# A change to a kernel

A Trainium2 kernel in Tile. Each change is traced through the code before it is run; then its result is given, and at the end why.

## The inputs

From the reference program:

~~~python
kernel_name = 'mk_gnn_resnorm_d1_gnn_r8_bc10ac'
def setup_inputs(seed: int=0):
    np.random.seed(seed)
    _w = jnp.asarray
    def _rec_inputs():
        import jax
        import jax.numpy as jnp
        _gk = jax.random.key(seed)
        x = -0.0008691 + 1 * jax.random.normal(jax.random.fold_in(_gk, 1), (6250, 128), jnp.float32)
        src = jax.random.randint(jax.random.fold_in(_gk, 2), (100000,), 0, 6250, jnp.int32)
        dst = jax.random.randint(jax.random.fold_in(_gk, 3), (100000,), 0, 6250, jnp.int32)
        _o = jnp.argsort(dst, stable=True)
        src = src[_o]
        dst = dst[_o]
        edge_type_2 = jax.random.randint(jax.random.fold_in(_gk, 12), (100000,), 0, 2, jnp.int32)
        return (x, src, dst, edge_type_2)
    x, src, dst, edge_type_2 = _rec_inputs()
    def _L0_gnn_setup():
        import jax, jax.numpy as jnp
        import numpy as np
        IN_DIM = 128
        OUT_DIM = 128
        N_NODES = 1250
        N_EDGES = 80000
        key = jax.random.key(seed)
        ks = jax.random.split(key, 9)
        X = jax.random.normal(ks[0], (N_NODES, IN_DIM), dtype=jnp.float32)
        edge_index = jax.random.randint(ks[1], (2, N_EDGES), 0, N_NODES, dtype=jnp.int64)
        edge_types = jax.random.randint(ks[2], (N_EDGES,), 0, 2, dtype=jnp.int64)
        s = 1.0 / np.sqrt(IN_DIM)
        W_data = jax.random.uniform(ks[3], (OUT_DIM, IN_DIM), minval=-s, maxval=s, dtype=jnp.float32)
        b_data = jax.random.uniform(ks[4], (OUT_DIM,), minval=-s, maxval=s, dtype=jnp.float32)
        W_control = jax.random.uniform(ks[5], (OUT_DIM, IN_DIM), minval=-s, maxval=s, dtype=jnp.float32)
        b_control = jax.random.uniform(ks[6], (OUT_DIM,), minval=-s, maxval=s, dtype=jnp.float32)
        W_self = jax.random.uniform(ks[7], (OUT_DIM, IN_DIM), minval=-s, maxval=s, dtype=jnp.float32)
        b_self = jax.random.uniform(ks[8], (OUT_DIM,), minval=-s, maxval=s, dtype=jnp.float32)
        return {'X': X, 'edge_index': edge_index, 'edge_types': edge_types, 'W_data': W_data, 'b_data': b_data, 'W_control': W_control, 'b_control': b_control, 'W_self': W_self, 'b_self': b_self}
    _L0_gnn_all = _L0_gnn_setup()
    _L0_gnn_in = {k: v for k, v in _L0_gnn_all.items() if k in ('W_data', 'b_data', 'W_control', 'b_control', 'W_self', 'b_self')}
    del _L0_gnn_all
    return {'x': x, 'src': src, 'dst': dst, 'edge_type_2': edge_type_2, 'L0_gnn_W_data': _L0_gnn_in['W_data'], 'L0_gnn_b_data': _L0_gnn_in['b_data'], 'L0_gnn_W_control': _L0_gnn_in['W_control'], 'L0_gnn_b_control': _L0_gnn_in['b_control'], 'L0_gnn_W_self': _L0_gnn_in['W_self'], 'L0_gnn_b_self': _L0_gnn_in['b_self']}
~~~

## The kernel

This version passes the check below. Parts that the changes do not touch are left out, as marked.

~~~python
from contextlib import ExitStack
from math import prod
import concourse.bass as bass
import concourse.tile as tile
from concourse import mybir
from concourse.bass import ds
from concourse.masks import make_identity
from concourse._compat import with_exitstack
F32 = mybir.dt.float32
BF16 = mybir.dt.bfloat16
I32 = mybir.dt.int32
AF = mybir.ActivationFunctionType
ALU = mybir.AluOpType
AX = mybir.AxisListType
SP = mybir.EngineType.SP
ACT = mybir.EngineType.Activation
PSUM = bass.MemoryType.PSUM
DRAM = bass.MemoryType.DRAM
P = 128
D = 128
D3 = 3 * D
N = 6250
E = 100000
NB = 49
NP = NB * P
EPS = 1e-05
BAD = 1e6
WN = 160
KT = 21
WIN = KT * P
GROUPS = [1, 2] + [4] * 8
NW = sum(GROUPS)
R = 32
W4 = WN - P
NT = 2 * NB
NS = 25
LIST = 64
EL = 6
BASE = 128.0
NGB = -(-(N - NW * WN) // P)
GT = [-(-(min(P, N - NW * WN - P * i) * 17) // P) + 1 for i in range(NGB)]
NBD = -(-(NW + NGB) // 16) * 16
RH = 4
RL = E // (125 * RH)
class Buf:
    def __init__(self, plan, pool, shape, dtype, name, bufs=1, room=None):
        self.pool, self.shape, self.dtype, self.name, self.bufs, self.room = (
            pool, shape, dtype, name, bufs, room)
        plan.rings.setdefault(name, []).append(self)
        self.users, self.keys, self.tile = [], {}, None
    @property
    def t(self):
        if self.tile is None:
            if self.room is None:
                self.tile = self.pool.tile(self.shape, self.dtype, name=self.name, bufs=self.bufs)
            else:
                p, *dims = self.shape
                t = self.pool.tile([p, self.room], self.dtype, name=self.name, bufs=self.bufs)
                names = "abcd"[: len(dims)]
                sizes = dict(zip(names, dims))
                self.tile = t[:, : prod(dims)].rearrange(
                    f"p ({' '.join(names)}) -> p {' '.join(names)}", **sizes)
        return self.tile
class Op:
    __slots__ = ("alts", "due", "lat", "deps", "after", "left", "ready", "start", "end", "out",
                 "index", "engine")
    def __init__(self, alts, due, lat):
        self.alts, self.due, self.lat = alts, due, lat
        self.deps, self.after, self.out = [], [], []
class Plan:
    SEM = 0.12
    OTHER = 0.5
    def __init__(self):
        self.ops, self.rings = [], {}
    def add(self, engine, dur, fn, due, r=(), w=(), lat=0.0):
        alts = engine if isinstance(engine, list) else [(engine, dur, fn)]
        op = Op(alts, due, lat)
        op.index = len(self.ops)
        self.ops.append(op)
        deps = set()
        for items, writes in ((r, False), (w, True)):
            for item in items:
                b, key = item if isinstance(item, tuple) else (item, None)
                for k, (ws, rs) in b.keys.items():
                    if key is None or k is None or k == key:
                        deps.update(ws)
                        if writes:
                            deps.update(rs)
                if writes and key is None:
                    b.keys = {}
                ws, rs = b.keys.setdefault(key, ([], []))
                if writes:
                    b.keys[key] = ([op], [])
                else:
                    rs.append(op)
                if not b.users or b.users[-1] is not op:
                    b.users.append(op)
        deps.discard(op)
        op.deps = list(deps)
        return op
    def since(self, op, engine):
        return op.ready + (0.0 if op.alts[0][0] == engine else self.OTHER)
    def run(self):
# ... lines 104 to 123 left out
        def offer(op):
            for e, _, _ in op.alts:
                lists.setdefault(e, []).append(op)
                free.setdefault(e, 0.0)
# ... lines 128 to 132 left out
        while len(order) < n:
            best = None
            for e, cand in lists.items():
# ... lines 136 to 142 left out
                if best is None or (t0, op.due) < best[:2]:
                    best = (t0, op.due, e, op)
            if best is None:
                raise ValueError(self.stuck())
            t0, _, e, op = best
            dur, fn = next((d, f) for a, d, f in op.alts if a == e)
            op.start, op.end, op.engine = t0, t0 + dur, e
            free[e] = op.end
            for a, _, _ in op.alts:
                lists[a].remove(op)
            order.append((t0, len(order), op, fn))
            for o in op.out:
                if op in o.deps:
                    same = op.lat == 0 and all(a == e for a, _, _ in o.alts)
                    o.ready = max(o.ready, op.end + (0.0 if same else op.lat + self.SEM))
                    o.left -= 1
                if op in o.after:
                    o.ready = max(o.ready, op.start)
                    o.left -= 1
                if not o.left:
# ... lines 163 to 169 left out
        done = lambda o: o.left == -1 or hasattr(o, "start")
# ... lines 171 to 181 left out
def split(n, parts):
    return [n // parts + (i < n % parts) for i in range(parts)]
@with_exitstack
def kernel_body(ctx, tc, x, xt, edges, w, bias, out):
    nc = tc.nc
    const = ctx.enter_context(tc.tile_pool(name="const", bufs=1))
    total = const.tile([1, 1], I32, name="total")
    with ExitStack() as main:
        sums_over_windows(main, tc, x, xt, edges, w, bias, out, total)
    matched = nc.values_load(total[0:1, 0:1])
    with tc.If(matched != E), ExitStack() as rest:
        sums_over_all(rest, tc, x, xt, edges, w, bias, out)
def dve(cols, rate=1.04):
    return 0.07 + cols * rate / 1000
def act(cols):
    return 0.055 + cols / 1200
def sums_over_windows(ctx, tc, x, xt, edges, w, bias, out, total):
    nc = tc.nc
    V, A, G, T, S = nc.vector, nc.scalar, nc.gpsimd, nc.tensor, nc.sync
    dram = ctx.enter_context(tc.tile_pool(name="dram", bufs=1, space=DRAM))
    const = ctx.enter_context(tc.tile_pool(name="consts", bufs=1))
    work = ctx.enter_context(tc.tile_pool(name="work", bufs=2))
    ps = ctx.enter_context(tc.tile_pool(name="ps", bufs=1, space=PSUM))
    ctx.enter_context(tc.manual_schedule())
    plan = Plan()
    add = plan.add
    table = dram.tile([NT * P, D3], BF16, name="table")
    packed = dram.tile([len(GROUPS), 2, P, NT], BF16, name="packed")
    def B(pool, shape, dtype, name, bufs=1, room=None):
        return Buf(plan, pool, shape, dtype, name, bufs, room)
    def C(shape, dtype, name):
        return Buf(plan, const, shape, dtype, name, 1)
    T0 = 36.0
    TW = 13.0
    LAT = 0.15
    r0 = C([125, RH, 1], I32, "r0")
    add("SP", 0.1, lambda: S.dma_start(
        r0.t, edges.rearrange("(p h k) c -> p h (k c)", p=125, h=RH)[:, :, 1:2]), -10.0, w=[r0],
        lat=4.0)
    w_sb = C([D, D3], F32, "w_sb")
    b1 = C([1, D3], F32, "b1")
    add("ACT", 0.1, lambda: A.dma_start(w_sb.t, w), 0.0, [], [w_sb], lat=2.5)
    add("ACT", 0.1, lambda: A.dma_start(b1.t, bias), 0.0, [], [b1], lat=2.5)
    iota_f = C([P, P], F32, "iota_f")
    add("POOL", 0.4, lambda: G.iota(iota_f.t, pattern=[[1, P]], base=0, channel_multiplier=0,
                                    allow_small_or_imprecise_dtypes=True), 0.0, w=[iota_f])
    pid = C([P, 1], F32, "pid")
    add("POOL", 0.2, lambda: G.iota(pid.t, pattern=[[0, 1]], base=0, channel_multiplier=1,
                                    allow_small_or_imprecise_dtypes=True), 0.0, w=[pid])
    def vec(due, cols, fn, r, w, rate=1.04):
        return add("DVE", dve(cols, rate), fn, due, r, w)
    bound_f = C([P, NBD], F32, "bound_f")
# ... lines 234 to 253 left out
    iota1_b = C([P, WN], BF16, "iota1_b")
# ... lines 255 to 279 left out
    vec(1.5, P, lambda: V.tensor_scalar_mul(minus.t, ident.t, -1.0), [ident], [minus])
    wbase = C([P, NW], I32, "wbase")
    add("POOL", 0.2, lambda: G.iota(wbase.t, pattern=[[WN, NW]], base=-1, channel_multiplier=0),
        0.3, w=[wbase])
    one3 = C([P, P], BF16, "one3")
    vec(0.3, P, lambda: V.memset(one3.t, 0.0), [], [one3], 0.3)
    for i in range(3):
        vec(0.3, P, lambda i=i: V.memset(one3.t[R * i : R * i + 1, :], 1.0), [], [one3], 0.3)
    counts = C([P, len(GROUPS) + NGB], F32, "counts")
    low = lambda: B(ps, [P, 512], F32, "vt", 1)
    begun = C([125, RH, NBD], F32, "begun")
    r0f = C([125, RH], F32, "r0f")
    vec(0.3, 1, lambda: V.tensor_copy(r0f.t, r0.t[:, :, 0]), [r0], [r0f])
    sh0 = [125, RH, NBD]
    vec(0.3, RH * NBD, lambda: V.tensor_tensor(
        begun.t, bound_f.t[:125, None, :].to_broadcast(sh0), r0f.t[:, :, None].to_broadcast(sh0),
        op=ALU.is_gt), [r0f, bound_f], [begun])
    row_ps = low()
    def count_rows():
        for h in range(RH):
            T.matmul(row_ps.t[:NBD, 0:1], begun.t[:, h, :], ones.t[:125], start=h == 0,
                     stop=h == RH - 1)
# ... lines 302 to 311 left out
        in_offset=bass.IndirectOffsetOnAxis(ap=row_i.t[:, 0:1], axis=0)),
# ... lines 313 to 329 left out
    for a, b, top in tops:
        vec(0.9, b - a, lambda a=a, b=b, top=top: V.tensor_scalar_min(
            first.t[:, a:b], first_ps.t[:1, a:b], float(top)), [first_ps], [(first, a)])
    def load_edges(b, n, out_, due, buf, key, engine):
        def fn():
            eng, typ = (S, SP) if engine == "SP" else (A, ACT)
            if b:
                at = nc.values_load(
                    first.t[0:1, b : b + 1], engines=(typ,), min_val=0, max_val=E - n,
                    skip_runtime_bounds_check_because="it counts edges and is held to E - n")
                src = edges[ds(at, n), :]
            else:
                src = edges[:n, :]
            eng.dma_start(out_(), src.rearrange("(p k) c -> p k c", k=n // P))
        add(engine, 1.0 if b else 0.1, fn, due, [first] if b else [], [(buf, key)], lat=2.0)
    left = C([1, D3], F32, "left")
    mid = C([1, D3], BF16, "mid")
    brows = C([P, D3], BF16, "brows")
    vec(0.2, D3, lambda: V.memset(brows.t, 0.0), [], [brows], 0.3)
    add("ACT", 0.4, lambda: A.copy(brows.t[:1], b1.t), 0.5, [b1], [brows])
    vec(0.5, D3, lambda: V.tensor_sub(left.t, b1.t, brows.t[:1]), [b1, brows], [left])
    add("ACT", 0.4, lambda: A.copy(mid.t, left.t), 0.5, [left], [mid])
    vec(0.5, D3, lambda: V.tensor_sub(brows.t[2 * R : 2 * R + 1], left.t, mid.t), [left, mid],
        [(brows, 2)])
    add("ACT", 0.4, lambda: A.copy(brows.t[R : R + 1], mid.t), 0.6, [mid], [(brows, 1)])
    evict = lambda o, src, cols, due, r, w, lat=0.0: add(
        [("ACT", act(cols), lambda: A.copy(o(), src())),
         ("DVE", dve(cols), lambda: V.tensor_copy(o(), src()))], None, None, due, r, w, lat)
    copy = lambda o, src, cols, due, r, w: add(
        [("ACT", 0.1 + cols / 1000, lambda: A.copy(o(), src())),
         ("DVE", 0.11 + cols * 0.00104, lambda: V.tensor_copy(o(), src()))], None, None, due, r, w)
    m3 = C([P, NT, D3], BF16, "m3")
    tv = table.rearrange("(b p) c -> p b c", p=P)
    table_b = Buf(plan, None, None, None, "table_b")
    packed_b = Buf(plan, None, None, None, "packed_b")
    CH = 4
    XC = 4 * WN
    MS = 1.3
    DQ = 10
    chunks = {}
    m3_key = lambda g: [(m3, (min(g, NS - 1), i)) for i in range(3)]
    for q in range(NS):
        bs = range(2 * q, min(2 * q + 2, NB))
        nb = len(bs)
        c = 2 * q // CH
        due = 4.0 + MS * q
        if c not in chunks:
            n = min(CH, NB - c * CH) * P
            chunks[c] = xa = B(work, [D, n], F32, "xc", 3, XC)
            e = ("ACT", A) if c % 2 else ("SP", S)
            add(e[0], 0.1, lambda xa=xa, c=c, n=n, e=e: e[1].dma_start(
                xa.t, xt[:, c * CH * P : c * CH * P + n]), due - 4, [], [xa], lat=3.0)
        xa = chunks[c]
        mp = B(ps, [P, 512], F32, "g", 3)
        for i, b in enumerate(bs):
            def product(i=i, b=b, c=c, xa=xa, mp=mp, q=q):
                o = mp.t[:, 256 * i : 256 * i + 256]
                at = (b - c * CH) * P
                T.matmul(o, xa.t[:, at : at + P], w_sb.t[:, : 2 * D], start=i == 0, stop=False,
                         skip_group_check=True)
                T.matmul(o, one3.t, brows.t[:, : 2 * D], start=False, stop=q < DQ,
                         skip_group_check=True)
            add("PE", 0.58, product, due, [xa, w_sb, one3, brows], [mp])
        ts = slice(4 * q, 4 * q + 2 * nb)
        n = 2 * nb * D
        pv3 = lambda mp=mp, nb=nb: mp.t[:, : 2 * nb * D].rearrange("p (t f) -> p t f", f=D)
        mv3 = lambda i, ts=ts: m3.t[:, ts, i * D : (i + 1) * D]
        if q < DQ:
# ... lines 398 to 400 left out
            add("DVE", dve(n), lambda pv3=pv3, mv3=mv3, r1=r1: V.tensor_sub(r1.t, pv3(), mv3(0)),
                due + 1.2, [mp, (m3, (q, 0))], [r1])
            add("ACT", act(n), lambda mv3=mv3, r1=r1: A.copy(mv3(1), r1.t), due + 1.8, [r1],
                [(m3, (q, 1))])
            add("DVE", dve(n), lambda mv3=mv3, r1=r1: V.tensor_sub(mv3(2), r1.t, mv3(1)),
                due + 2.4, [r1, (m3, (q, 1))], [(m3, (q, 2))])
        for i in range(3 if q >= DQ else 0):
            d = due + 0.6 + 1.2 * i
            evict(lambda mv3=mv3, i=i: mv3(i), pv3, n, d, [mp], [(m3, (q, i))])
            if i < 2:
                def less_(mp=mp, ts=ts, i=i, nb=nb):
                    for h in range(nb):
                        T.matmul(mp.t[:, 256 * h : 256 * h + 256], minus.t,
                                 m3.t[:, ts.start + 2 * h : ts.start + 2 * h + 2,
                                      i * D : (i + 1) * D],
                                 start=False, stop=i == 1, skip_group_check=True)
                add("PE", 0.11 * nb, less_, d + 0.6, [minus, (m3, (q, i))], [mp])
        e = ("ACT", A) if q % 2 else ("SP", S)
        add(e[0], 0.1, lambda ts=ts, e=e: e[1].dma_start(tv[:, ts, :], m3.t[:, ts, :]), due + 8,
            m3_key(q), [(table_b, q)], lat=3.5)
    def own(o, lhs, n):
        qs = [(j, min(R, n - R * j)) for j in range(-(-n // R))]
        for j, m in qs:
            T.matmul(o(j, m), lhs(j, m), w_sb.t[:, 2 * D :], start=False, stop=False,
                     skip_group_check=True)
        for j, m in qs:
            T.matmul(o(j, m), one3.t[:, :m], brows.t[:, 2 * D :], start=False, stop=False,
                     skip_group_check=True)
    def close(tag, n0, step, rows, sums_a, block, due):
        nw = len(sums_a)
        nb = nw + bool(block)
        m0 = rows
        xr = B(work, [P, nb, D], F32, "xr" + tag, 2, (5 if tag == "" else 1) * D)
        h = xr
        pick = lambda ap: ap[n0 : n0 + nw * step, :].rearrange("(b p) f -> p b f", p=step)[:m0]
        late = m3_key(6)
        add("SP", 0.1, lambda: S.dma_start(xr.t[:m0, :nw, :], pick(x)), due - 20, late,
            [(xr, ("x", k)) for k in range(nw)], lat=2.5)
        mb = R * len(block)
        if block:
            xb = B(work, [D, len(block), W4], F32, "xb", 2, 4 * W4)
            for j, (at, _) in enumerate(block):
                add("SP", 0.1, lambda at=at, j=j: S.dma_start(
                    xr.t[R * j : R * j + R, nw, :], x[at : at + R, :]), due - 20, late,
                    [(xr, ("x", nw + j))], lat=2.5)
                add("SP", 0.1, lambda at=at, j=j: S.dma_start(
                    xb.t[:, j, :], xt[:, at : at + R]), due - 20, late, [(xb, j)], lat=2.5)
            f = low()
            def mms():
                o = lambda j, m: f.t[R * j : R * j + R, :D]
                for j, (_, bs) in enumerate(block):
                    T.matmul(o(j, R), fold.t, bs.t, start=True, stop=False, skip_group_check=True)
                own(o, lambda j, m: xb.t[:, j, :], mb)
            add("PE", 0.6, mms, due, [xb, w_sb, one3, brows, fold] + [b for _, b in block], [f])
        mv = B(work, [P, nb, 2], F32, "mv" + tag, 2, 10)
        for k in range(nb):
            if k < nw:
                a, da = sums_a[k]
                m = m0
                s = B(work, [P, D], F32, "s", 3)
                add("ACT", act(D), lambda a=a, s=s, m=m: A.copy(s.t[:m], a.t[:m, 0:D]), da, [a],
                    [s])
                for c in (1, 2):
                    vec(da, D, lambda a=a, s=s, c=c, m=m: V.tensor_add(
                        s.t[:m], s.t[:m], a.t[:m, c * D : (c + 1) * D]), [a, s], [s])
                keys = [("x", k)]
                got, src = s, lambda s=s, m=m: s.t[:m]
            else:
                da, m = due + 1, mb
                keys = [("x", nw + j) for j in range(len(block))]
                got, src = f, lambda f=f, m=m: f.t[:m, :D]
            vec(da, D, lambda src=src, k=k, m=m: V.scalar_tensor_tensor(
                h.t[:m, k, :], src(), 0.0, xr.t[:m, k, :], op0=ALU.max, op1=ALU.add),
                [got] + [(xr, key) for key in keys], [(h, ("a", k))] + [(h, key) for key in keys])
            st = B(work, [P, 6], F32, "st", 4)
            add("DVE", 0.2, lambda k=k, st=st, m=m: V.bn_stats(st.t[:m], h.t[:m, k, :]), da + 1,
                [(h, ("a", k))], [st])
            add("DVE", 0.1, lambda k=k, st=st, m=m: V.bn_aggr(mv.t[:m, k, :], st.t[:m]), da + 1,
                [st], [(mv, k)])
        v, s0, rr, q, rstd, nm = (B(work, [P, nb], F32, k + tag, 2, 5)
                                  for k in ("v", "s0", "rr", "q", "rstd", "nm"))
        due2 = due + 2
        parts = [(slice(0, nb), m0)] if not block or mb == m0 else [
            (slice(0, nw), m0), (slice(nw, nb), mb)]
        for c, m in parts:
            small = lambda fn, r, w, e="DVE", d=.07: add(e, d, fn, due2, r, w)
            key = c.start
            small(lambda c=c, m=m: V.tensor_scalar_add(v.t[:m, c], mv.t[:m, c, 1], EPS), [mv],
# ... lines 489 to 515 left out
        for j, (at, _) in enumerate(block):
# ... lines 517 to 519 left out
    def ranks(gi, w0, nw, when, step, engines):
# ... lines 521 to 529 left out
        fl = lambda b: b.t.rearrange("p k w d -> p (k w) d")
        f2 = lambda b: b.t.rearrange("p k w -> p (k w)")[:, :, None].to_broadcast([P, n, 2])
        F = lambda name, dt=F32: B(work, [P, KT, nw], dt, name, 1, rm)
        F2 = lambda name: B(work, [P, KT, nw, 2], BF16, name, 1, 2 * rm)
        rel, lows, inside, far, u, pay = (F(k) for k in ("rel", "low", "inside", "far", "u", "pay"))
        cb, lo = F("cb", I32), F("lo", I32)
# ... lines 536 to 570 left out
        for ci in range(4):
            hot, k0, k1 = hots[ci], ks[ci], ks[ci + 1]
            for k in range(k0, k1):
                due = when + 2 + step * k
                vec(due - (2.0 if k else 0.5), nw * NT, lambda k=k, hot=hot, k0=k0: V.tensor_tensor(
# ... lines 576 to 579 left out
                    [st1, iota1_b], [(hot, k)], 0.52)
                def mm(wt, k, start, stop, hot=hot, k0=k0):
                    m = hot.t[:, k - k0].rearrange("p w c -> p (w c)")
                    for j in range(4):
                        T.matmul(acc.t[R * j : R * j + R, : nw * NT], wt.t[:, R * j : R * j + R],
                                 m, start=start, stop=stop, skip_group_check=True)
# ... lines 586 to 607 left out
            for i, f in enumerate((lo1, to1)):
# ... lines 609 to 611 left out
                vec(dc, m * R, lambda tf=tf: tf(V), [hr, f], [(two, i)], 0.52)
            def scatter(k0=k0, k1=k1, two=two, hot=hot):
                for k in range(k0, k1):
                    for i in range(nw):
                        q = 64 * (i % 2)
                        T.matmul(vv()[q : q + 64, i // 2, :],
                                 two.t[:, (k - k0) * nw + i].rearrange("p f r -> p (f r)"),
                                 hot.t[:, k - k0, i, :], start=k == 0 and i < 2, stop=k == KT - 1,
                                 skip_group_check=True)
# ... lines 621 to 625 left out
        def take():
            if both:
                A.copy(vs.t[:, :both], vv()[:, :both])
            if both < nh:
                A.copy(vs.t[:64, both], vv()[:64, both])
        add("ACT", act(nh * NT), take, d2 + 1, [vt], [vs])
        def put():
            if both:
                S.dma_start(packed[gi, :both].rearrange("h p c -> p h c"), vs.t[:, :both])
            if both < nh:
                S.dma_start(packed[gi, both, :64], vs.t[:64, both])
        add("SP", 0.1, put, d2 + 1, [vs], [(packed_b, gi)], lat=2.0)
        to_d = B(work, [P, nw, NS, 2], BF16, "to_d", 2, 4 * NS * 2)
        for t in range(4):
            nx = NS if t < 2 else NS - 1
            for par in range(min(2, nw)):
                pn = (nw + 1 - par) // 2
                copy(lambda t=t, par=par, nx=nx: to_d.t[R * t : R * t + R, par : nw : 2, :nx, :],
                     lambda t=t, par=par, nx=nx, pn=pn:
                     vs.t[par * 64 + R : par * 64 + 2 * R, :pn, t : NT : 4][:, :, :, None]
                     .to_broadcast([R, pn, nx, 2]), pn * nx * 2, d2 + 2, [vs],
                     [(to_d, ("m", t, par))])
        pv = B(work, [P, nw, KT], F32, "pv", 1, rm)
        d3 = d2 + 3
        vec(d3, n, lambda: V.scalar_tensor_tensor(
            pv.t, slot.t.rearrange("p k w -> p w k"), BASE + R - 0.5,
            pay.t.rearrange("p k w -> p w k"), op0=ALU.is_ge, op1=ALU.mult), [slot, pay], [pv])
        m8 = B(work, [P, nw, 8], F32, "m8", 1, 32)
        for i in range(nw):
            vec(d3, KT, lambda i=i: V.max(m8.t[:, i, :], pv.t[:, i, :]), [pv], [(m8, i)])
        fl8 = B(work, [P, nw, 8], F32, "fl8", 1, 32)
        n8 = B(work, [P, nw], F32, "n8", 1, 4)
# ... lines 658 to 663 left out
        def prefix():
            for j in range(4):
                T.matmul(sp_ps.t[R * j : R * j + R, 0:nw], ltri.t[:, R * j : R * j + R], n8b.t,
                         start=True, stop=True, skip_group_check=True)
# ... lines 668 to 671 left out
        s4 = [P, nw, EL, 2]
# ... lines 673 to 691 left out
        def listed():
            for i in range(nw):
                q = 64 * (i % 2)
                o = 8 + 4 * (i // 2)
                for e in range(EL):
                    T.matmul(sp_ps.t[q : q + 64, o : o + 3], hl.t[:, i * EL + e, :],
                             f4.t[:, i, e, :], start=e == 0, stop=e == EL - 1,
                             skip_group_check=True)
        add("PE", 0.03 * nw * EL, listed, d3, [hl, f4], [sp_ps])
        ls = B(work, [P, nh, 3], F32, "ls", 1, 6)
        at = B(work, [P, nh], I32, "at", 1, 2)
# ... lines 703 to 709 left out
        for par in range(min(2, nw)):
# ... lines 711 to 748 left out
        return to_d, gls
    def sums(gi, w0, nw, placed):
        to_d, gls = placed
        xc = B(work, [D, nw * WN], F32, "xc", 3, XC)
# ... lines 753 to 755 left out
        for i in range(nw):
# ... lines 757 to 766 left out
                add("DVE", dve(half * NT, 0.26), lambda sp=sp, rs=rs: V.tensor_scalar(
                    sp.t[:, rs], sp.t[:, rs], pid1.t, None, op0=ALU.is_equal), due - 4 + q,
                    [sp, pid1], [sp])
# ... lines 770 to 779 left out
            for g in range(NS):
# ... lines 781 to 783 left out
                def stage1(g=g, gp=gp, sp=sp, last=last):
                    for t in range(2 if last else 4):
                        T.matmul(gp.t[R * t : R * t + R, :D3], sp.t[:, :, 4 * g + t],
                                 m3.t[:, 4 * g + t, :], start=True, stop=True)
# ... lines 788 to 796 left out
                def stage2(g=g, gs=gs, a=a, hot2=hot2, last=last):
                    for j in range(4):
                        T.matmul(a.t[R * j : R * j + R, :D3], hot2.t[:, g, R * j : R * j + R],
                                 gs.t, start=g == 0, stop=False, skip_group_check=True)
                    for c in range(3):
                        T.matmul(a.t[R * c : R * c + R, D3:], hot2.t[:, g, P:],
                                 gs.t[:, c * D : (c + 1) * D], start=False, stop=last,
                                 skip_group_check=True)
                add("PE", 0.22, stage2, d + 0.9, [gs, (hot2, g // 5)], [a])
                if g == 12:
                    def own_a(i=i, a=a, xc=xc):
                        own(lambda j, m: a.t[R * j : R * j + R, :D],
                            lambda j, m: xc.t[:, i * WN + R * j : i * WN + R * j + R], P)
                    add("PE", 0.3, own_a, d + 1, [xc, w_sb, one3, brows], [a])
            bs = B(work, [3 * R, D], F32, "bs", 5)
            evict(lambda bs=bs: bs.t, lambda a=a: a.t[: 3 * R, D3:], D, due + TW + 0.8, [a], [bs])
            got.append((w0 + i, a, due + TW + 0.8, bs))
        return got
    def gathered(bi, when, step):
        nt, n0 = GT[bi], NW * WN + bi * P
        nn = min(P, N - n0)
        gi = len(GROUPS) + bi
        top = max(GT)
        G2 = lambda name, dt=F32: B(work, [P, nt], dt, "t_" + name, 2, top)
        raw = B(work, [P, nt, 3], I32, "t_raw", 2, 3 * top)
        load_edges(NW + bi, nt * P, lambda: raw.t, when - 12, raw, None, "SP")
        rel, lows, ins, far, code = (G2(k) for k in ("rel", "lows", "ins", "far", "code"))
        cb, idx = G2("cb", I32), G2("idx", I32)
        d = when - 6
        vec(d, nt, lambda: V.tensor_scalar_add(rel.t, raw.t[:, :, 1], 1.0 - n0), [raw], [rel])
        vec(d, nt, lambda: V.tensor_single_scalar(lows.t, rel.t, nn + 0.5, op=ALU.is_lt), [rel],
            [lows])
        vec(d, nt, lambda: V.scalar_tensor_tensor(
            ins.t, rel.t, 0.5, lows.t, op0=ALU.is_ge, op1=ALU.mult,
            accum_out=counts.t[:, gi : gi + 1]), [rel, lows], [ins, (counts, gi)])
        vec(d, nt, lambda: V.tensor_single_scalar(cb.t, raw.t[:, :, 0], 7,
                                                  op=ALU.arith_shift_right), [raw], [cb])
        vec(d, nt, lambda: V.tensor_single_scalar(far.t, raw.t[:, :, 2], 0.0, op=ALU.not_equal),
            [raw], [far])
        vec(d, nt, lambda: V.tensor_add(far.t, far.t, cb.t), [far, cb], [far])
        vec(d, nt, lambda: V.scalar_tensor_tensor(
            idx.t, far.t, 128.0, raw.t[:, :, 0], op0=ALU.mult, op1=ALU.add), [far, raw], [idx])
        vec(d, nt, lambda: V.tensor_mul(code.t, rel.t, ins.t), [rel, ins], [code])
        xc = B(work, [D, P], F32, "t_xc", 2)
        add("SP", 0.1, lambda: S.dma_start(xc.t[:, :nn], xt[:, n0 : n0 + nn]), when, m3_key(6), [xc],
            lat=2.5)
        ga = B(ps, [P, 512], F32, "ga", 1)
        for k in range(nt):
            at = when + step * k
            m = B(work, [P, D3], BF16, "t_msg", 8)
            add("POOL", 1.25, lambda m=m, k=k: G.indirect_dma_start(
                out=m.t, out_offset=None, in_=table[:, :],
                in_offset=bass.IndirectOffsetOnAxis(ap=idx.t[:, k : k + 1], axis=0)),
                at, [idx, table_b], [m], lat=2.0)
            hot = B(work, [P, P], BF16, "t_hot", 4)
            vec(at + 2, P, lambda hot=hot, k=k: V.tensor_scalar(
                hot.t, iota1_b.t[:, :P], code.t[:, k : k + 1], None, op0=ALU.is_equal),
                [code, (iota1_b, 0)], [hot], 0.26)
            def mm(m=m, hot=hot, k=k):
                for j in range(-(-nn // R)):
                    T.matmul(ga.t[R * j : R * j + R, :D3], hot.t[:, R * j : R * j + R], m.t,
                             start=k == 0, stop=False, skip_group_check=True)
            add("PE", 0.165, mm, at + 4.5, [hot, m], [ga])
        end = when + step * nt + 6
        add("PE", 0.3, lambda: own(lambda j, m: ga.t[R * j : R * j + m, :D],
                                   lambda j, m: xc.t[:, R * j : R * j + m], nn), end,
            [xc, w_sb, one3, brows], [ga])
        close("g", n0, nn, nn, [(ga, end)], [], end + 2)
    w0 = 0
    todo = []
    for gi, nw in enumerate(GROUPS):
        if gi == 0:
            when, step, engines = 3.0, 0.9, ["SP"]
        elif gi == 1:
            when, step, engines = 18.0, 1.1, ["SP", "ACT"]
        else:
            when, step, engines = T0 + w0 * TW - 58, 1.8, ["SP"]
            if gi == 2:
                when, step = 36.0, 1.3
        todo.append((gi, w0, nw, when, step, engines))
        w0 += nw
    placed = [ranks(*a) for a in todo]
    held = []
    for gi, w0, nw, *_ in todo:
        got = sums(gi, w0, nw, placed[gi])
        held += [(i * WN + P, bs) for i, _, _, bs in got]
        block, held = (held, []) if gi else ([], held)
        close("", w0 * WN, WN, P, [(a, d) for _, a, d, _ in got], block,
              T0 + (w0 + nw) * TW + 2)
    total_tiles = sum(GT)
    g0, g1 = T0 + 2 * TW, T0 + (NW - 2) * TW
    done = 0
    for bi, nt in enumerate(GT):
        gathered(bi, g0 + (g1 - g0) * done / total_tiles, (g1 - g0) / max(total_tiles, 20))
        done += nt
    total_ps = low()
    nt = len(GROUPS) + NGB
    add("PE", 0.1, lambda: T.matmul(total_ps.t[:1, :nt], ones.t, counts.t, start=True, stop=True),
        1e4, [ones, counts], [total_ps])
    total_f = C([1, 1], F32, "total_f")
    vec(1e4, nt, lambda: V.tensor_reduce(total_f.t, total_ps.t[:1, :nt], axis=AX.X, op=ALU.add),
        [total_ps], [total_f])
    vec(1e4, 1, lambda: V.tensor_copy(total, total_f.t), [total_f], [])
    plan.run()
def sums_over_all(ctx, tc, x, xt, edges, w, bias, out):
    nc = tc.nc
    dram = ctx.enter_context(tc.tile_pool(name="dram_all", bufs=1, space=DRAM))
    const = ctx.enter_context(tc.tile_pool(name="const_all", bufs=1))
    work = ctx.enter_context(tc.tile_pool(name="work_all", bufs=2))
    ps = ctx.enter_context(tc.tile_pool(name="ps_all", bufs=1, space=PSUM))
    EC = 125
    rows = dram.tile([2 * NP, D], F32, name="rows_all")
    own = dram.tile([NP, D], F32, name="own_all")
    sums = dram.tile([N + P, D], F32, name="sums")
    w_sb = const.tile([D, D3], F32, name="w_all")
    nc.sync.dma_start(w_sb, w)
    b_sb = const.tile([1, D3], F32, name="b_all")
    nc.sync.dma_start(b_sb, bias)
    one = const.tile([1, P], F32, name="one_all")
    nc.vector.memset(one, 1.0)
    for b in range(NB):
        xs = work.tile([D, P], F32, name="xs_all")
        nc.sync.dma_start(xs, xt[:, b * P : (b + 1) * P])
        y = ps.tile([P, D3], F32, name="y_all")
        nc.tensor.matmul(y, xs, w_sb, start=True, stop=False)
        nc.tensor.matmul(y, one, b_sb, start=False, stop=True)
        ys = work.tile([P, D3], F32, name="ys_all")
# ... lines 924 to 928 left out
    ident = const.tile([P, P], F32, name="ident_all")
    make_identity(nc, ident)
    earlier = const.tile([P, P], F32, name="earlier")
    nc.vector.memset(earlier, 1.0)
    nc.gpsimd.affine_select(earlier, earlier, pattern=[[-1, P]], compare_op=ALU.is_gt,
                            fill=0.0, base=0, channel_multiplier=1)
    spare = const.tile([P, 1], F32, name="spare")
    nc.gpsimd.iota(spare, pattern=[[0, 1]], base=N, channel_multiplier=1,
                   allow_small_or_imprecise_dtypes=True)
    zero = const.tile([P, D], F32, name="zero")
    nc.vector.memset(zero, 0.0)
    for n0 in range(0, N + P, P):
        n = min(P, N + P - n0)
        nc.sync.dma_start(sums[n0 : n0 + n, :], zero[:n])
    with tc.For_i(0, E, EC) as i:
        e = work.tile([EC, 3], I32, name="e")
        nc.sync.dma_start(e, edges[ds(i, EC), :])
        far = work.tile([EC, 1], I32, name="far_all")
        nc.vector.tensor_scalar(far, e[:, 2:3], 0.0, float(NP), op0=ALU.not_equal, op1=ALU.mult)
        idx1 = work.tile([EC, 1], I32, name="idx1")
        nc.vector.tensor_add(idx1, far, e[:, 0:1])
        m = work.tile([EC, D], F32, name="m")
# ... lines 951 to 954 left out
        to = work.tile([EC, 1], F32, name="to")
        nc.vector.tensor_copy(to, e[:, 1:2])
        to_ps = ps.tile([EC, EC], F32, name="to_ps")
        nc.tensor.transpose(to_ps, to.to_broadcast([EC, EC]), ident[:EC, :EC])
        same = work.tile([EC, EC], F32, name="same")
        nc.vector.tensor_single_scalar(same, to_ps, to, op=ALU.is_equal)
        again = work.tile([EC, EC], F32, name="again")
        n_again = work.tile([EC, 1], F32, name="n_again")
        nc.vector.scalar_tensor_tensor(again, same, 1.0, earlier[:EC, :EC], op0=ALU.mult,
                                       op1=ALU.mult, accum_out=n_again)
        away = work.tile([EC, 1], F32, name="away")
        nc.vector.tensor_sub(away, spare[:EC], to)
        nc.vector.scalar_tensor_tensor(away, n_again, 0.0, away, op0=ALU.is_gt, op1=ALU.mult)
        dest = work.tile([EC, 1], I32, name="dest")
        nc.vector.tensor_add(dest, away, to)
        sum_ps = ps.tile([EC, D], F32, name="sum_ps")
        nc.tensor.matmul(sum_ps, same, m, start=True, stop=True)
        sm = work.tile([EC, D], F32, name="sm")
# ... lines 973 to 977 left out
    for b in range(NB):
# ... lines 979 to 981 left out
        for name, src in (("s_in", sums), ("o_in", own), ("x_in", x)):
            t = work.tile([P, D], F32, name=name)
            nc.sync.dma_start(t[:n], src[bs, :])
            parts.append(t)
        h = work.tile([P, D], F32, name="h_all")
        nc.vector.tensor_add(h[:n], parts[0][:n], parts[1][:n])
        nc.vector.scalar_tensor_tensor(h[:n], h[:n], 0.0, parts[2][:n], op0=ALU.max, op1=ALU.add)
        st = work.tile([P, 6], F32, name="st_all")
        nc.vector.bn_stats(st[:n], h[:n])
        mv = work.tile([P, 2], F32, name="mv_all")
        nc.vector.bn_aggr(mv[:n], st[:n])
        v = work.tile([P, 4], F32, name="v_all")
# ... lines 994 to 1003 left out
def kernel(x, src, dst, edge_type_2, L0_gnn_W_data, L0_gnn_b_data, L0_gnn_W_control,
# ... lines 1005 to 1021 left out
    args = [
        nc.dram_tensor(name, a.shape, mybir.dt.from_np(a.dtype), kind="ExternalInput").ap()
        for name, a in arrays.items()
    ]
    args.append(nc.dram_tensor("out_0", (N, D), F32, kind="ExternalOutput").ap())
# ... lines 1027 to 1031 left out
~~~

## The check

Each version is built for the chip and then run in the instruction-level simulator with its race detector on. The run must end, and the outputs must be finite and agree with the reference within bounds. A version can fail by a data race, a semaphore race, a deadlock, NaN or inf, wrong values, a read of memory that it has not written, or a refusal by the build. The simulator fills memory that was never written with NaN and refuses most reads of bytes that still belong to an earlier tile. Tile gives a tile its slot at its first write; tiles of one tag take their slots in the order in which the code first writes them, while other ready work may be reordered; a deadlock over slots is found when the kernel is built.

## Change 1, to the kernel above

~~~diff
--- before.py
+++ after.py
@@ -39,6 +39,7 @@
 BASE = 128.0
 NGB = -(-(N - NW * WN) // P)
 GT = [-(-(min(P, N - NW * WN - P * i) * 17) // P) + 1 for i in range(NGB)]
+GB = 4
 NBD = -(-(NW + NGB) // 16) * 16
 RH = 4
 RL = E // (125 * RH)
@@ -68,7 +69,7 @@
         self.alts, self.due, self.lat = alts, due, lat
         self.deps, self.after, self.out = [], [], []
 class Plan:
-    SEM = 0.12
+    HOP = {"PE": 0.22, "ACT": 0.15, "DVE": 0.11, "POOL": 0.12, "SP": 0.12}
     OTHER = 0.5
     def __init__(self):
         self.ops, self.rings = [], {}
@@ -154,7 +155,7 @@
             for o in op.out:
                 if op in o.deps:
                     same = op.lat == 0 and all(a == e for a, _, _ in o.alts)
-                    o.ready = max(o.ready, op.end + (0.0 if same else op.lat + self.SEM))
+                    o.ready = max(o.ready, op.end + (0.0 if same else op.lat + self.HOP[e]))
                     o.left -= 1
                 if op in o.after:
                     o.ready = max(o.ready, op.start)
@@ -213,7 +214,7 @@
         return Buf(plan, const, shape, dtype, name, 1)
     T0 = 36.0
     TW = 13.0
-    LAT = 0.15
+    LAT = 0.1
     r0 = C([125, RH, 1], I32, "r0")
     add("SP", 0.1, lambda: S.dma_start(
         r0.t, edges.rearrange("(p h k) c -> p h (k c)", p=125, h=RH)[:, :, 1:2]), -10.0, w=[r0],
@@ -358,6 +359,8 @@
     copy = lambda o, src, cols, due, r, w: add(
         [("ACT", 0.1 + cols / 1000, lambda: A.copy(o(), src())),
          ("DVE", 0.11 + cols * 0.00104, lambda: V.tensor_copy(o(), src()))], None, None, due, r, w)
+    acopy = lambda o, src, cols, due, r, w: add(
+        "ACT", 0.1 + cols / 1000, lambda: A.copy(o(), src()), due, r, w)
     m3 = C([P, NT, D3], BF16, "m3")
     tv = table.rearrange("(b p) c -> p b c", p=P)
     table_b = Buf(plan, None, None, None, "table_b")
@@ -376,11 +379,11 @@
         if c not in chunks:
             n = min(CH, NB - c * CH) * P
             chunks[c] = xa = B(work, [D, n], F32, "xc", 3, XC)
-            e = ("ACT", A) if c % 2 else ("SP", S)
+            e = ("ACT", A) if c == 1 else ("SP", S)
             add(e[0], 0.1, lambda xa=xa, c=c, n=n, e=e: e[1].dma_start(
-                xa.t, xt[:, c * CH * P : c * CH * P + n]), due - 4, [], [xa], lat=3.0)
+                xa.t, xt[:, c * CH * P : c * CH * P + n]), due - 5, [], [xa], lat=3.0)
         xa = chunks[c]
-        mp = B(ps, [P, 512], F32, "g", 3)
+        mp = B(ps, [P, 512], F32, *(("a", 2) if q % 5 > 2 else ("g", 3)))
         for i, b in enumerate(bs):
             def product(i=i, b=b, c=c, xa=xa, mp=mp, q=q):
                 o = mp.t[:, 256 * i : 256 * i + 256]
@@ -415,9 +418,11 @@
                                       i * D : (i + 1) * D],
                                  start=False, stop=i == 1, skip_group_check=True)
                 add("PE", 0.11 * nb, less_, d + 0.6, [minus, (m3, (q, i))], [mp])
-        e = ("ACT", A) if q % 2 else ("SP", S)
-        add(e[0], 0.1, lambda ts=ts, e=e: e[1].dma_start(tv[:, ts, :], m3.t[:, ts, :]), due + 8,
-            m3_key(q), [(table_b, q)], lat=3.5)
+        if q % 2 or q == NS - 1:
+            t0 = 4 * (q - q % 2)
+            add("SP", 0.1, lambda t0=t0, t1=ts.stop: S.dma_start(
+                tv[:, t0:t1, :], m3.t[:, t0:t1, :]), due + 8, m3_key(q) + m3_key(q - q % 2),
+                [(table_b, q)], lat=4.5)
     def own(o, lhs, n):
         qs = [(j, min(R, n - R * j)) for j in range(-(-n // R))]
         for j, m in qs:
@@ -439,12 +444,14 @@
         mb = R * len(block)
         if block:
             xb = B(work, [D, len(block), W4], F32, "xb", 2, 4 * W4)
+            b0, b1_ = block[0][0] - P, block[-1][0] + R
             for j, (at, _) in enumerate(block):
                 add("SP", 0.1, lambda at=at, j=j: S.dma_start(
                     xr.t[R * j : R * j + R, nw, :], x[at : at + R, :]), due - 20, late,
                     [(xr, ("x", nw + j))], lat=2.5)
-                add("SP", 0.1, lambda at=at, j=j: S.dma_start(
-                    xb.t[:, j, :], xt[:, at : at + R]), due - 20, late, [(xb, j)], lat=2.5)
+            add("SP", 0.1, lambda: S.dma_start(
+                xb.t, xt[:, b0:b1_].rearrange("d (b p) -> d b p", p=WN)[:, :, P:]), due - 20, late,
+                [xb], lat=2.5)
             f = low()
             def mms():
                 o = lambda j, m: f.t[R * j : R * j + R, :D]
@@ -458,22 +465,20 @@
                 a, da = sums_a[k]
                 m = m0
                 s = B(work, [P, D], F32, "s", 3)
-                add("ACT", act(D), lambda a=a, s=s, m=m: A.copy(s.t[:m], a.t[:m, 0:D]), da, [a],
-                    [s])
-                for c in (1, 2):
-                    vec(da, D, lambda a=a, s=s, c=c, m=m: V.tensor_add(
-                        s.t[:m], s.t[:m], a.t[:m, c * D : (c + 1) * D]), [a, s], [s])
+                vec(da, D3 + 70, lambda a=a, s=s, m=m: V.tensor_reduce(
+                    s.t[:m], a.t[:m, :D3].rearrange("p (c d) -> p d c", c=3), axis=AX.X,
+                    op=ALU.add), [a], [s])
                 keys = [("x", k)]
                 got, src = s, lambda s=s, m=m: s.t[:m]
             else:
                 da, m = due + 1, mb
                 keys = [("x", nw + j) for j in range(len(block))]
                 got, src = f, lambda f=f, m=m: f.t[:m, :D]
-            vec(da, D, lambda src=src, k=k, m=m: V.scalar_tensor_tensor(
+            vec(da, D + 70, lambda src=src, k=k, m=m: V.scalar_tensor_tensor(
                 h.t[:m, k, :], src(), 0.0, xr.t[:m, k, :], op0=ALU.max, op1=ALU.add),
                 [got] + [(xr, key) for key in keys], [(h, ("a", k))] + [(h, key) for key in keys])
             st = B(work, [P, 6], F32, "st", 4)
-            add("DVE", 0.2, lambda k=k, st=st, m=m: V.bn_stats(st.t[:m], h.t[:m, k, :]), da + 1,
+            add("DVE", 0.28, lambda k=k, st=st, m=m: V.bn_stats(st.t[:m], h.t[:m, k, :]), da + 1,
                 [(h, ("a", k))], [st])
             add("DVE", 0.1, lambda k=k, st=st, m=m: V.bn_aggr(mv.t[:m, k, :], st.t[:m]), da + 1,
                 [st], [(mv, k)])
@@ -640,7 +645,7 @@
             nx = NS if t < 2 else NS - 1
             for par in range(min(2, nw)):
                 pn = (nw + 1 - par) // 2
-                copy(lambda t=t, par=par, nx=nx: to_d.t[R * t : R * t + R, par : nw : 2, :nx, :],
+                acopy(lambda t=t, par=par, nx=nx: to_d.t[R * t : R * t + R, par : nw : 2, :nx, :],
                      lambda t=t, par=par, nx=nx, pn=pn:
                      vs.t[par * 64 + R : par * 64 + 2 * R, :pn, t : NT : 4][:, :, :, None]
                      .to_broadcast([R, pn, nx, 2]), pn * nx * 2, d2 + 2, [vs],
@@ -812,56 +817,78 @@
             evict(lambda bs=bs: bs.t, lambda a=a: a.t[: 3 * R, D3:], D, due + TW + 0.8, [a], [bs])
             got.append((w0 + i, a, due + TW + 0.8, bs))
         return got
-    def gathered(bi, when, step):
-        nt, n0 = GT[bi], NW * WN + bi * P
-        nn = min(P, N - n0)
-        gi = len(GROUPS) + bi
-        top = max(GT)
-        G2 = lambda name, dt=F32: B(work, [P, nt], dt, "t_" + name, 2, top)
-        raw = B(work, [P, nt, 3], I32, "t_raw", 2, 3 * top)
-        load_edges(NW + bi, nt * P, lambda: raw.t, when - 12, raw, None, "SP")
-        rel, lows, ins, far, code = (G2(k) for k in ("rel", "lows", "ins", "far", "code"))
-        cb, idx = G2("cb", I32), G2("idx", I32)
-        d = when - 6
-        vec(d, nt, lambda: V.tensor_scalar_add(rel.t, raw.t[:, :, 1], 1.0 - n0), [raw], [rel])
-        vec(d, nt, lambda: V.tensor_single_scalar(lows.t, rel.t, nn + 0.5, op=ALU.is_lt), [rel],
+    gbase = C([P, NGB], I32, "gbase")
+    add("POOL", 0.2, lambda: G.iota(gbase.t, pattern=[[P, NGB]], base=NW * WN - 1,
+                                    channel_multiplier=0), 3, w=[gbase])
+    def gathered(bis, when, step):
+        nt, k_ = GT[bis[0]], len(bis)
+        n = nt * k_
+        gi = len(GROUPS) + bis[0]
+        top = GB * max(GT)
+        raw = B(work, [P, k_, nt, 3], I32, "t_raw", 2, 3 * top)
+        for j, bi in enumerate(bis):
+            load_edges(NW + bi, nt * P, lambda j=j: raw.t[:, j], when - 14 + 0.1 * j, raw, j, "SP")
+        G2 = lambda name, dt=F32: B(work, [P, k_, nt], dt, "t_" + name, 1, top)
+        rel, lows, ins, far = (G2(k) for k in ("rel", "lows", "ins", "far"))
+        cb, idx = G2("cb", I32), B(work, [P, n], I32, "t_idx", 2, top)
+        code = B(work, [P, n, 2], BF16, "t_code", 2, 2 * top)
+        d = when - 8
+        nn = min(P, N - NW * WN - P * bis[0])
+        fl = lambda b: b.t.rearrange("p b k -> p (b k)")
+        f2 = lambda b: fl(b)[:, :, None].to_broadcast([P, n, 2])
+        vec(d, n, lambda: V.tensor_sub(
+            rel.t, raw.t[:, :, :, 1], gbase.t[:, bis[0] : bis[0] + k_, None].to_broadcast(
+                [P, k_, nt])), [raw, gbase], [rel])
+        vec(d, n, lambda: V.tensor_single_scalar(lows.t, rel.t, nn + 0.5, op=ALU.is_lt), [rel],
             [lows])
-        vec(d, nt, lambda: V.scalar_tensor_tensor(
+        vec(d, n, lambda: V.scalar_tensor_tensor(
             ins.t, rel.t, 0.5, lows.t, op0=ALU.is_ge, op1=ALU.mult,
             accum_out=counts.t[:, gi : gi + 1]), [rel, lows], [ins, (counts, gi)])
-        vec(d, nt, lambda: V.tensor_single_scalar(cb.t, raw.t[:, :, 0], 7,
-                                                  op=ALU.arith_shift_right), [raw], [cb])
-        vec(d, nt, lambda: V.tensor_single_scalar(far.t, raw.t[:, :, 2], 0.0, op=ALU.not_equal),
-            [raw], [far])
-        vec(d, nt, lambda: V.tensor_add(far.t, far.t, cb.t), [far, cb], [far])
-        vec(d, nt, lambda: V.scalar_tensor_tensor(
-            idx.t, far.t, 128.0, raw.t[:, :, 0], op0=ALU.mult, op1=ALU.add), [far, raw], [idx])
-        vec(d, nt, lambda: V.tensor_mul(code.t, rel.t, ins.t), [rel, ins], [code])
-        xc = B(work, [D, P], F32, "t_xc", 2)
-        add("SP", 0.1, lambda: S.dma_start(xc.t[:, :nn], xt[:, n0 : n0 + nn]), when, m3_key(6), [xc],
-            lat=2.5)
-        ga = B(ps, [P, 512], F32, "ga", 1)
-        for k in range(nt):
-            at = when + step * k
-            m = B(work, [P, D3], BF16, "t_msg", 8)
-            add("POOL", 1.25, lambda m=m, k=k: G.indirect_dma_start(
-                out=m.t, out_offset=None, in_=table[:, :],
-                in_offset=bass.IndirectOffsetOnAxis(ap=idx.t[:, k : k + 1], axis=0)),
-                at, [idx, table_b], [m], lat=2.0)
-            hot = B(work, [P, P], BF16, "t_hot", 4)
-            vec(at + 2, P, lambda hot=hot, k=k: V.tensor_scalar(
-                hot.t, iota1_b.t[:, :P], code.t[:, k : k + 1], None, op0=ALU.is_equal),
-                [code, (iota1_b, 0)], [hot], 0.26)
-            def mm(m=m, hot=hot, k=k):
-                for j in range(-(-nn // R)):
-                    T.matmul(ga.t[R * j : R * j + R, :D3], hot.t[:, R * j : R * j + R], m.t,
-                             start=k == 0, stop=False, skip_group_check=True)
-            add("PE", 0.165, mm, at + 4.5, [hot, m], [ga])
-        end = when + step * nt + 6
-        add("PE", 0.3, lambda: own(lambda j, m: ga.t[R * j : R * j + m, :D],
-                                   lambda j, m: xc.t[:, R * j : R * j + m], nn), end,
-            [xc, w_sb, one3, brows], [ga])
-        close("g", n0, nn, nn, [(ga, end)], [], end + 2)
+        vec(d, n, lambda: V.tensor_single_scalar(cb.t, raw.t[:, :, :, 0], 7,
+                                                 op=ALU.arith_shift_right), [raw], [cb])
+        vec(d, n, lambda: V.tensor_single_scalar(far.t, raw.t[:, :, :, 2], 0.0,
+                                                 op=ALU.not_equal), [raw], [far])
+        vec(d, n, lambda: V.tensor_add(far.t, far.t, cb.t), [far, cb], [far])
+        vec(d, n, lambda: V.scalar_tensor_tensor(
+            idx.t.rearrange("p (b k) -> p b k", k=nt), far.t, 128.0, raw.t[:, :, :, 0],
+            op0=ALU.mult, op1=ALU.add), [far, raw], [idx])
+        vec(d, 2 * n, lambda: V.tensor_tensor(code.t, f2(rel), f2(ins), op=ALU.mult), [rel, ins],
+            [code])
+        KB = 6
+        for j, bi in enumerate(bis):
+            n0 = NW * WN + bi * P
+            xc = B(work, [D, P], F32, "t_xc", 2)
+            start = when + step * nt * j
+            add("SP", 0.1, lambda xc=xc, n0=n0: S.dma_start(xc.t[:, :nn], xt[:, n0 : n0 + nn]),
+                start, m3_key(6), [xc], lat=2.5)
+            ga = B(ps, [P, 512], F32, "ga", 1)
+            for k in range(nt):
+                at = start + step * k
+                kk = j * nt + k
+                if k % KB == 0:
+                    kn = min(KB, nt - k)
+                    hot = B(work, [P, kn, P], BF16, "t_hot", 2, KB * P)
+                    s4 = [P, kn, P // 2, 2]
+                    vec(at + 1, kn * P, lambda hot=hot, kk=kk, kn=kn, s4=s4: V.tensor_tensor(
+                        hot.t.rearrange("p k (c d) -> p k c d", d=2),
+                        iota1_b.t[:, :P].rearrange("p (c d) -> p c d", d=2)[:, None]
+                        .to_broadcast(s4), code.t[:, kk : kk + kn, None, :].to_broadcast(s4),
+                        op=ALU.is_equal), [code, (iota1_b, 0)], [hot], 0.52)
+                m = B(work, [P, D3], BF16, "t_msg", 6)
+                add("POOL", 1.25, lambda m=m, kk=kk: G.indirect_dma_start(
+                    out=m.t, out_offset=None, in_=table[:, :],
+                    in_offset=bass.IndirectOffsetOnAxis(ap=idx.t[:, kk : kk + 1], axis=0)),
+                    at, [idx, table_b], [m], lat=2.0)
+                def mm(m=m, hot=hot, k=k, ga=ga):
+                    for i in range(-(-nn // R)):
+                        T.matmul(ga.t[R * i : R * i + R, :D3], hot.t[:, k % KB, R * i : R * i + R],
+                                 m.t, start=k == 0, stop=False, skip_group_check=True)
+                add("PE", 0.165, mm, at + 4.5, [hot, m], [ga])
+            end = start + step * nt + 6
+            add("PE", 0.3, lambda ga=ga, xc=xc: own(
+                lambda i, m: ga.t[R * i : R * i + m, :D],
+                lambda i, m: xc.t[:, R * i : R * i + m], nn), end, [xc, w_sb, one3, brows], [ga])
+            close("g", n0, nn, nn, [(ga, end)], [], end + 2)
     w0 = 0
     todo = []
     for gi, nw in enumerate(GROUPS):
@@ -883,12 +910,15 @@
         block, held = (held, []) if gi else ([], held)
         close("", w0 * WN, WN, P, [(a, d) for _, a, d, _ in got], block,
               T0 + (w0 + nw) * TW + 2)
-    total_tiles = sum(GT)
     g0, g1 = T0 + 2 * TW, T0 + (NW - 2) * TW
+    step = max((g1 - g0) / max(sum(GT), 20), 1.3)
     done = 0
-    for bi, nt in enumerate(GT):
-        gathered(bi, g0 + (g1 - g0) * done / total_tiles, (g1 - g0) / max(total_tiles, 20))
-        done += nt
+    full = len(GT) - (GT[-1] != GT[0])
+    for b0 in range(0, NGB, GB):
+        for bis in (range(b0, min(b0 + GB, full)), range(max(b0, full), min(b0 + GB, NGB))):
+            if len(bis):
+                gathered(list(bis), g0 + step * done, step)
+                done += sum(GT[bi] for bi in bis)
     total_ps = low()
     nt = len(GROUPS) + NGB
     add("PE", 0.1, lambda: T.matmul(total_ps.t[:1, :nt], ones.t, counts.t, start=True, stop=True),
~~~

### Trace

1. The diff in order.
- `GB = 4` is new. `SEM` becomes a per-engine `HOP` table, used only in `o.ready`. `LAT` goes from 0.15 to 0.1.
- `acopy` is new: the ACT-only form of `copy`.
- Chunk loads of `xc` go to ACT only for c == 1, and are due one unit earlier.
- `mp` comes from PSUM ring "a" (2) when q % 5 > 2, else from "g" (3).
- Table stores cover two q each, on SP, keyed `(table_b, q)`.
- `xb` is filled by one strided DMA instead of one per window of the block.
- In `close`, one copy and two adds into `s` become one `tensor_reduce` from PSUM. Some durations change.
- `to_d` is copied by `acopy`.
- `gbase` is new. `gathered` takes a list of blocks: new shapes for `t_raw`, `t_idx`, `t_code`, `t_hot`, `t_msg`, and one `counts` column per call.
- The driver loop batches the blocks.

2. Constants. `NW` = 1 + 2 + 32 = 35 and NW * WN = 5600, so 650 nodes remain and `NGB` = 6. `GT` is 18 for the first five blocks. The last has 10 nodes: ceil(170/128) + 1 = 3. `len(GROUPS)` = 10, so `counts` is [128, 16].

3. `HOP[e]`: does every engine name have a key? Printed `add` calls use PE, ACT, DVE, POOL and SP, and all five are present. Whether a left-out line of `run` still names `SEM` is not visible.

4. The "a" ring for `mp`: q = 3, 4, 8, 9, ... use it. The shape is [P, 512] F32, 2048 bytes, one bank. The `a` tiles in the printed sums code reach column 384 and beyond, so they are a full bank too. The first matmul has `start=i == 0`, which clears that bank's bits; i = 1 lands on clear bits in columns 256..511 and overwrites. Two buffers of one ring are ordered by the plan through `plan.rings`; that code is partly left out. All `mp` buffers are created before any sums buffer, and computing m3 needs nothing from the sums. No cycle is visible.

5. Table stores. q = 1: t0 = 0, t1 = 8, keys of q 1 and 0. q = 13: t0 = 48, t1 = 56. q = 24: t0 = 96, ts.stop = 96 + 2 = 98 = NT. Every column 0..97 is stored once, and both m3 key sets are read. The gathers read `table_b` with key None, which collects every keyed writer. Nothing is lost here.

6. `xb`. For gi = 1 the block holds windows 0, 1, 2 with starts 128, 288, 448. b0 = 0 and b1_ = 480, which splits as 3 x 160, and `[:, :, P:]` gives [128, 3, 32], equal to xb.t with W4 = 32. For gi = 9, windows 31..34: b0 = 4960, b1_ = 5600, 4 x 160. The write has key None and the matmul reads `xb` with key None. Order and shape agree.

7. `tensor_reduce` in `close`: the input is a.t[:m, :384] viewed as [m, 128, 3], one PSUM input on VectorE, with output `s` in SBUF. The same three pieces are added. The Trainium skill's PSUM page permits VectorE reads there.

8. `gathered`, batches. full = 6 - 1 = 5. b0 = 0: range(0, 4), then range(5, 4), which is empty. b0 = 4: range(4, 5), then range(5, 6). The calls are [0,1,2,3], [4], [5].

9. Index arithmetic. `gbase` column b = 5599 + 128b, so rel = dst + 1 - n0, as before. For bis = [4], column 4 is 6111 and n0 = 6112. raw is [128, 4, 18, 3] = 216 elements, exactly its room of 3 * 72. The four loads write keys 0..3, and the DVE reads use key None, so they wait for all four. `nn` is 128 for all of the first batch and 10 for the last.

10. `t_hot` and `t_code`. nt = 18 gives batches at k = 0, 6, 12 of 6; nt = 3 gives kn = 3. Room is 768 bf16. Code values 0..128 are exact in bf16, and out-of-range edges become 0. kk runs 0..71 in the first call, inside n = 72. The lambdas bind `hot`, `ga`, `xc`, `kk` as defaults. Two hot buffers over 18 tiles: batch 3 waits for the matmuls of batch 1, whose gathers need only m slots freed by earlier matmuls. No cycle appears.

11. Space: `t_hot` goes from 1024 to 3072 bytes and `t_raw` from 432 to 1728, while `t_msg` drops by 1536. Net growth is a few KiB, and the total cannot be formed from what is printed.

12. `counts`: is every column still written? The old body ran `accum_out=counts.t[:, gi : gi + 1]` with gi = 10 + bi, so for bi 0..5 it wrote columns 10..15. The new one has `gi = len(GROUPS) + bis[0]`, so the three calls write 10 + 0 = 10, 10 + 4 = 14 and 10 + 5 = 15. Columns 11, 12 and 13 have no writer here.

13. Who else could fill 11..13? `counts = C([P, len(GROUPS) + NGB], ...)` is followed at once by `low` and `begun`, with no memset among the printed lines. The diff adds none, and the old version had no need of one, since each block wrote its own column. `ranks` has gi 0..9, so its groups do not correspond to these columns. A clear inside left-out lines of the setup cannot be seen.

14. The reader: `nt = len(GROUPS) + NGB` = 16 and `T.matmul(total_ps.t[:1, :nt], ones.t, counts.t, ...)` reads all 16 columns. The plan's dependency on `counts` finds only existing writers, so the matmul is issued with 11..13 untouched. Those bytes hold the NaN fill. total_ps columns 11..13 become NaN, and the reduce over 16 columns makes `total_f` NaN. The copy into I32 then decides `matched != E`. The fallback might even give right outputs, but the unwritten read and its NaN precede it.

15. Ranking: the unwritten columns are read on every schedule, since no op writes them. The other places closed on arithmetic, or rest on left-out code without a visible fault. Cause and symptom sit together: a matmul reading never-written SBUF, then NaN on the way to the total. The forecast takes the read as the first event, with NaN as the alternative name. The remaining chance of a pass is a hidden clear of `counts`.

Verdict before the run: it reads memory that it has not written, or goes out of bounds (chance of passing: 14 in 100).

### Result

The version read memory that it had not written, or went out of bounds.

~~~text
RuntimeError: Attempt to read data for sbuf tensor counts_131 (id: 34) accessed memory that's partially uninitialized
~~~

## Trying a fix

Steps 12 to 14 of the trace found this fault: `counts_131` in the message is the tile `counts`, partially uninitialized because columns 11 to 13 have no writer. A repair has to give those columns a zero before `total_ps` is computed; clearing the tile once keeps the batching.

~~~diff
--- before.py
+++ after.py
@@ -288,4 +288,5 @@
         vec(0.3, P, lambda i=i: V.memset(one3.t[R * i : R * i + 1, :], 1.0), [], [one3], 0.3)
     counts = C([P, len(GROUPS) + NGB], F32, "counts")
+    vec(0.3, len(GROUPS) + NGB, lambda: V.memset(counts.t, 0.0), [], [counts])
     low = lambda: B(ps, [P, 512], F32, "vt", 1)
     begun = C([125, RH, NBD], F32, "begun")
~~~

The memset writes all 16 columns under key None, so every later keyed writer of `counts` depends on it and cannot be overwritten by it. Columns 11 to 13 then add zero to the total. The tile's size does not change, so no space is added. One more early VectorE operation may shift the planned order. A second fault hidden behind the late read, such as a wrong value, is the main remaining risk. Chance of passing: 88 in 100.

The patched version passed the check.

The patched version passed, which confirms that columns 11 to 13 lacked only a value; it was not run on a chip. The patch cures the fault: zeros add nothing to the sums in columns 10, 14 and 15. It gives up no part of the batching and adds one small VectorE write ahead of the keyed writers. Zeroing the columns is not the only repair, so the words "has to" before the patch were too strong. Another place to mend is the column numbering: one column per call, with `counts` and the final `nt` narrowed to 13.

## Why change 1 failed

The deciding rule, that a plain matmul may not read never-written bytes, comes from the check's statement and the message. The counting comes from the code.

On a chip (not run), leftover SBUF bytes would enter `total` and steer `matched != E`. Most likely the fallback would run needlessly and the outputs might still be right, but the branch would rest on garbage. The previous kernel was protected because six calls wrote columns 10 to 15 one by one.

The trace in hindsight. The forecast was right, and steps 12 to 14 decided it. The result settles the doubt of step 13: no left-out line clears columns 11 to 13, and the patched version adds exactly that clear. Steps 3 and 4 leaned on left-out lines of `run` for `SEM` and the ring order. The build reached the simulator, so no build refusal came from them. Step 11 formed no space total, and the build's success answers it. The NaN that step 14 follows was not reached, since the checker stopped at the read. Step 1 is wrong in one detail that decides nothing: `t_msg` gets no new shape. It stays `[P, D3]` in BF16, and only its buffer count goes from 8 to 6, as step 11 counts it. The trace named no second fault, and the pass of the patched version showed none.

To carry over. When per-item calls that each write one column of a shared accumulator are merged into batches, list the columns still written and compare them with the width that the final reduction reads.
